# A change to a kernel

A Trainium2 kernel in raw Bass. Each change is traced through the code before it is run; then its result is given, and at the end why.

## The inputs

The reference program's inputs, by name, type and shape:

~~~text
x: float32 [2500, 512]
src: int32 [40000]
dst: int32 [40000]
L0_gnn_W: float32 [512, 512]
L0_gnn_b_w: float32 [512]
L0_gnn_a: float32 [1024]
L0_gnn_b_a: float32 []
L0_ffn_Wg: float32 [512, 8]
L0_ffn_bg: float32 [8]
L0_ffn_W1: float32 [8, 512, 256]
L0_ffn_b1: float32 [8, 256]
L0_ffn_W2: float32 [8, 256, 512]
L0_ffn_b2: float32 [8, 512]
~~~

## The kernel

This version passes the check below. Parts that the changes do not touch are left out, as marked.

~~~python
from contextlib import ExitStack
import concourse.bass as bass
from concourse import mybir
P = 128
F32 = mybir.dt.float32
F32R = mybir.dt.float32r
BF16 = mybir.dt.bfloat16
I32 = mybir.dt.int32
I16 = mybir.dt.int16
ALU = mybir.AluOpType
ACT = mybir.ActivationFunctionType
AX = mybir.AxisListType
# ... lines 13 to 15 left out
def gnn_moe_kernel(nc, E, x, x_cols, src, dst, dst_groups, gnn_W, gnn_b_w, gnn_a, gnn_b_a, Wg, bg, W1, b1, W2, b2, out):
    N, D = x.shape
    KT = D // P
    NT = -(-N // P)
    LAST = N - (NT - 1) * P
    NTN = NT * P
# ... lines 22 to 24 left out
    U = 4
    NG = -(-CH // GC)
    GC_LAST = CH - GC * (NG - 1)
    NGR = -(-NG // RING) * RING
    SR = U
    BACK = 2
    HD = D // 2
    HALF = HD + 1
# ... lines 33 to 38 stand in the diff
    ITEMS = 2 * NT
    TILES = (2 * N + NX * (P - 1)) // P
    ROUNDS = -(-TILES // 4)
    ROUNDS_MIN = -(-(-(-2 * N // P)) // 4)
    YR = 4
# ... lines 44 to 50 stand in the diff
        def sem(name):
            return ctx.enter_context(nc.semaphore(name))
        rden = sb("rden", [P, NT], F32)
        ident = sb("ident", [P, P], F32)
        stats = sb("stats", [P, 2, 2, 6], F32)
        mv = sb("mv", [P, 2, 2, 2], F32)
        std = sb("std", [P, 2, 2], F32)
        rstd = sb("rstd", [P, 2, 2], F32)
        shift = sb("shift", [P, 2, 2], F32)
# ... lines 60 to 65 stand in the diff
            for k in shape[1:]:
                n *= k
            return -(-n * (2 if dt in (BF16, I16) else 4) // 32) * 32
        def sg(name, shape, dt, into=None):
            top[0] += size(shape, dt)
            return (into or ctx).enter_context(nc.sbuf_tensor(name, shape, dt))
        def reach(name, end, into=None):
            if end > top[0]:
                sg(name, [P, (end - top[0]) // 4], F32, into)
            assert top[0] <= end
        first = ctx.enter_context(ExitStack())
        acc = sg("acc", [P, NT + 1, 2, HALF], F32, first)
        x_all = sg("x_all", [P, NT, D], F32, first)
        ring = top[0]
        layer = ctx.enter_context(ExitStack())
        sg("two_slots", [P, 2 * GC, ROW], F32, layer)
# ... lines 82 to 87 stand in the diff
        rows = sg("rows", [P, RING, GC, ROW], F32, first)
        assert layer_end <= top[0]
        before = top[0]
        E1 = sg("E1", [P, 3, GC, P], F32, first)
        E2x = sg("E2x", [P, 3, GC, P], F32, first)
        Wt = sg("Wt", [P, 3, GC, P], F32, first)
        S = sg("S", [P, SR + 1, GC, P], F32, first)
        after = top[0]
# ... lines 96 to 105 left out
        win_n = sg("win_n", [1, 3, NG], F32, first)
        zero_r = sg("zero_r", [1, NG], F32, first)
        win_w = sg("win_w", [1, 2, NGR + BACK], F32, first)
        s_dot = sg("s_dot", [P, 2, 2, 2], F32, first)
        s_dst = sg("s_dst", [P, NT], F32, first)
        cst2 = sg("cst2", [P, 2], F32, first)
        first.close()
# ... lines 113 to 120 stand in the diff
        bw_b = sg("bw_b", [P, D], F32, layer)
        assert top[0] <= after
        layer.close()
        top[0] = 0
        W2_hi = sg("W2_hi", [P, NX, HF, D], F32R)
        xg = sg("xg", [P, YR, D], F32)
        reach("gap1", size(acc.shape, F32))
        layer = ctx.enter_context(ExitStack())
        hot_r = sg("hot_r", [P, ITEMS, P], BF16, layer)
        reach("y_and_y_b", size(acc.shape, F32) + size([P, YR + 2, D], F32), layer)
        hot_v = sg("hot_v", [P, 2, ITEMS, TILES], BF16, layer)
        reach("hidden", size(acc.shape, F32) + size([P, YR + 8, D], F32), layer)
        hot_p = sg("hot_p", [P, 3, ITEMS, TILES], BF16, layer)
        hot_t = sg("hot_t", [P, ITEMS, TILES], BF16, layer)
        layer.close()
        hot_end, top[0] = top[0], size(acc.shape, F32)
        y = sg("y", [P, YR, D], F32)
        y_b = sg("y_b", [P, 2, D], F32)
        xgT = sg("xgT", [P, 2, KT * P], F32)
# ... lines 140 to 143 left out
        assert hot_end <= top[0]
        minus_i = sg("minus_i", [P, P], F32R)
        W1_e = sg("W1_e", [P, NX, KT, F], F32)
        W2_e = sg("W2_e", [P, NX, HF, D], F32)
# ... lines 148 to 156 left out
        layer = ctx.enter_context(ExitStack())
        second = top[0]
        xn2 = sg("xn2", [P, 2, 2, D], F32, layer)
        xnT = sg("xnT", [P, 2, KT, 2, P], F32, layer)
        layer.close()
        top[0] = second
        b2_b = sg("b2_b", [P, NX, D], F32)
        logT = sg("logT", [NX, 2, 2 * P], F32)
        Wg_sb = sg("Wg_sb", [P, KT, NX], F32)
# ... lines 166 to 199 left out
        begun = sg("begun", [1, 4 * ROUNDS, NX], F32)
        first_tile = sg("first_tile", [1, 4 * ROUNDS], F32)
        turn = sg("turn", [1, YR], I32)
        adds_i = sg("adds_i", [1, 4 * ROUNDS, YR], I32)
        adds_f = sg("adds_f", [1, 4 * ROUNDS, YR], F32)
        place_i = sg("place_i", [1, YR], I32)
        pair = [ctx.enter_context(nc.psum_tensor(f"ps{i}", [P, 2, 512], F32)) for i in range(4)]
# ... lines 207 to 213 stand in the diff
        ps_E2, ps_id = ps[6].rearrange("p (c n) -> p c n", c=GC), ps[7][:, 0:3 * HP]
        ps_logT = [ps[6], ps[7]]
        ps_logit, ps_sum, ps_inv, ps_share = ps[4], ps[5], ps[6], ps[7]
        ps_lo = [ps[2], ps[3]]
        ps_x, ps_hT, ps_hid, ps_y = ps[0], ps[1], [ps[2], ps[3]], [ps[4], ps[5]]
        def halves(ap):
            return ap.rearrange("p (a d) -> p a d", a=2)
        def x_of(t):
# ... lines 222 to 236 stand in the diff
        st_row = [[sem(f"st_row{s}{j}") for j in range(2)] for s in range(2)]
        got = [sem(f"got{r}") for r in range(RING)]
        exp_ok, id_ok = sem("exp_ok"), sem("id_ok")
        max_ok = [sem("max_ok0"), sem("max_ok1")]
        S_ok, agg_ok = sem("S_ok"), sem("agg_ok")
        xexp_ok, xmax_ok, xS_ok, xagg_ok = (sem(n) for n in ("xexp_ok", "xmax_ok", "xS_ok", "xagg_ok"))
        acc_ok, added, xadded, odd_ok = sem("acc_ok"), sem("added"), sem("xadded"), sem("odd_ok")
        st_xn = [[sem(f"st_xn_{s}{j}") for j in range(2)] for s in range(2)]
        ld_b = sem("ld_b")
        ld_late, ld_W1 = sem("ld_late"), sem("ld_W1")
        ld_W2 = [sem(f"ld_W2_{e}") for e in range(NX)]
        W2_hi_ok, W2_lo_ps, W2_lo_ok, hidT_lo = sem("W2_hi_ok"), sem("W2_lo_ps"), sem("W2_lo_ok"), sem("hidT_lo")
        minus_ok = sem("minus_ok")
        x1_ok, stats2_ok, aggr2_ok, std2_ok, rstd2_ok, xn2_ok = (sem(n) for n in (
            "x1_ok", "stats2_ok", "aggr2_ok", "std2_ok", "rstd2_ok", "xn2_ok"))
        xnT_ps, xnT_ok, logT_ps, logT_ok, logit_ps = (sem(n) for n in (
            "xnT_ps", "xnT_ok", "logT_ps", "logT_ok", "logit_ps"))
        shift_ok, exp2_ok, cnt_ok, cnt_ps = sem("shift_ok"), sem("exp2_ok"), sem("cnt_ok"), sem("cnt_ps")
        hot_v_ok, hot_ok, hot_p_ok = sem("hot_v_ok"), sem("hot_ok"), sem("hot_p_ok")
        inv_ps, share_ps, src_ok, routed = sem("inv_ps"), sem("share_ps"), sem("src_ok"), sem("routed")
        consts_ok, share_ok = sem("consts_ok"), sem("share_ok")
        st_x1 = sem("st_x1")
        gi_ok, si_ok = sem("gi_ok"), sem("si_ok")
        got_x = [sem(f"got_x{r}") for r in range(YR)]
        put_y = [sem(f"put_y{r}") for r in range(YR)]
# ... lines 262 to 268 stand in the diff
            return nc.s_assert_within(eng.snap(reg), 0, NX - 1,
                                      skip_runtime_bounds_check_because="the table's words are built so")
        def over_steps(eng, step):
            for u in range(4):
                step(u, u % 2)
            with eng.Fori(2, NT // 4 - 1) as i:
                for s in range(2):
                    step(2 * i + s, s)
            for u in range(NT // 2 - 2, NT // 2 + 2):
                step(u, u % 2)
        def over_tiles(eng, regs, step):
            def some(i, n, at):
                if regs:
                    experts(eng, regs[0:n + 1], i)
                for k in range(n):
                    step(at + k, i + k, regs[k + 1] if regs else None, regs[k] if regs else None,
# ... lines 285 to 287 left out
            n_rounds = rounds_in(eng)
            with eng.Fori(2, n_rounds) as b:
                some(4 * b, 4, 4)
            if regs:
                experts(eng, regs[0:3], 4 * n_rounds)
            for k in range(2):
                step(k, 4 * n_rounds + k, regs[k + 1] if regs else None, regs[k] if regs else None,
                     (False, k == 0, True))
            return n_rounds
        def slot_count(m, r):
            return 16 * (m // YR) + 16 if isinstance(m, int) else 4 * (m - r % YR) + 16
# ... lines 299 to 304 left out
        def window_words(eng, regs, i, back=0, each=RING):
            eng.load(regs, window[0:1, bass.ds(each * i + BACK - back, len(regs))])
# ... lines 307 to 310 left out
            return field(word, 0, 63, NW - 1)
        def extra_in(word):
            return field(word, 6, 31, NT - 1)
        def before_in(word):
            return field(word, 11, 4095, NG * NT)
        def window_of(value):
            return nc.s_assert_within(value, 0, NW - 1, skip_runtime_bounds_check_because="a window of the nodes")
# ... lines 318 to 366 stand in the diff
            sp.wait_ge(win_ok, 2)
            sp.wait_ge(row_ok, NT)
            sp.wait_ge(s_ok, NT // 2)
            def store_xn(u, s):
                for j in range(2):
                    sp.wait_ge(xn2_ok, 2 * u + j + 1)
                    sp.dma_start(xn_table[bass.ds((2 * u + j) * P, P), :], xn2[:, s, j, :]).then_inc(st_xn[s][j], 16)
            def load_W1(e):
                sp.dma_start(W1_e[:, bass.ds(e, 1), :, :].rearrange("p e k f -> p (e k) f"),
                             W1.rearrange("e (k p) f -> p e k f", p=P)[:, bass.ds(e, 1)]
# ... lines 377 to 379 left out
            def x_step(u, s):
                sp.wait_ge(x1_ok, 2 * u + 2)
                for j in range(2):
                    sp.dma_start(halves(result[bass.ds((2 * u + j) * P, P), :]), features(2 * u + j)).then_inc(st_x1, 16)
# ... lines 384 to 387 left out
            with sp.Fori(0, NX // 2) as i:
# ... lines 389 to 394 left out
            with sp.Fori(0, NX) as e:
# ... lines 396 to 398 left out
            for s in range(2):
                for j in range(2):
                    sp.wait_ge(st_xn[s][j], 16 * NT // 4)
            sp.wait_ge(logT_ps, NT // 2)
            sp.dma_start(b2_b[:, :, :].rearrange("p e d -> p (e d)"),
                         b2.rearrange("e d -> (e d)").partition_broadcast(P)).then_inc(ld_b, 16)
            sp.wait_ge(routed, 1)
# ... lines 406 to 413 stand in the diff
            nc.gpsimd.memset(rows[:, 0:2, :, ROW - 1:ROW], 0.0).then_inc(pads, 1)
            nc.gpsimd.memset(x_all[:, NT - 1, :], 0.0).then_inc(x_pad, 1)
            nc.gpsimd.memset(ident[:, :], 0.0).then_inc(zeros_ok, 1)
            pool.wait_ge(zeros_ok, 1)
            nc.gpsimd.affine_select(out=ident[:, :], in_=ident[:, :], compare_op=ALU.not_equal, fill=1.0, base=0,
                                    pattern=[[-1, P]], channel_multiplier=1).then_inc(ident_ok, 1)
            nc.gpsimd.iota(ring_id[:, 0:P], pattern=[[1, P]], base=0, channel_multiplier=0)
            nc.gpsimd.iota(ring_id[:, P:3 * HP], pattern=[[1, HP]], base=0, channel_multiplier=0)
            nc.gpsimd.iota(base[:, :], pattern=[[HP, NW]], base=0, channel_multiplier=0)
            nc.gpsimd.memset(sdst_w[:, NW - 1, 0:HP], 0.0)
# ... lines 424 to 430 stand in the diff
            m.then_inc(ids_ok, 1)
            def gather(g):
                if g >= RING - 1:
                    pool.wait_ge(agg_ok, g - RING + 2)
                for c in range(GC if g < NG - 1 else GC_LAST):
                    nc.gpsimd.indirect_dma_start(
                        out=rows[:, g % RING, c, :], out_offset=None, in_=table,
                        in_offset=bass.IndirectOffsetOnAxis(ap=srcT[:, GC * g + c:GC * g + c + 1], axis=0))\
# ... lines 439 to 453 left out
            nc.gpsimd.iota(beyond_i[:, :], pattern=[[0, ROUNDS], [P, YR]], base=NTN, channel_multiplier=1)
# ... lines 455 to 459 left out
            nc.gpsimd.iota(dst_row[:, 0:4 * ROUNDS], pattern=[[0, ROUNDS], [P, YR]], base=NTN, channel_multiplier=1)
            nc.gpsimd.iota(dst_row[:, 4 * ROUNDS:], pattern=[[0, 1]], base=NTN, channel_multiplier=1)
# ... lines 462 to 467 left out
            nc.gpsimd.affine_select(out=valid[:, :, :], in_=valid[:, :, :], compare_op=ALU.is_ge, fill=0.0,
                                    base=N - 1, pattern=[[0, 2], [-P, NT]], channel_multiplier=-1)\
                .then_inc(consts_ok, 1)
            def copy_gi(i, r):
                nc.gpsimd.tensor_copy(gi[:, r, :], src_row[:, bass.ds(i, 1)]).then_inc(gi_ok, 1)
            def copy_si(i, r):
                nc.gpsimd.tensor_copy(si[:, r, :], dst_row[:, bass.ds(i, 1)]).then_inc(si_ok, 1)
            words = [pool.alloc_register(f"pool_need{k}") for k in range(YR)]
            def needs(i):
                pool.load(words, need[0:1, bass.ds(i, YR)])
# ... lines 478 to 480 left out
            def row_step(i, r, has_gather=True):
                peeled = isinstance(i, int)
                has_add = not (peeled and i < LAG)
                def wait_to_add():
                    counts = adds_needed((r - LAG) % YR)
                    pool.wait_ge(y_ok, i - LAG + 1)
                    for k in range(YR):
                        pool.wait_ge(put_y[k], counts[k])
                    pool.sem_inc(add_free, 1)
# ... lines 490 to 499 left out
                if not (peeled and i + 1 < LAG):
                    if not (peeled and i + 1 - LAG < YR):
                        pool.wait_ge(put_y[(r + 1 - LAG) % YR], slot_count(i + 1 - LAG, r + 1 - LAG))
# ... lines 503 to 505 left out
                if has_gather:
                    nc.gpsimd.indirect_dma_start(
                        out=xg[:, r, :], out_offset=None, in_=xn_table,
                        in_offset=bass.IndirectOffsetOnAxis(ap=gi[:, r, :], axis=0)).then_inc(got_x[r], 16)
# ... lines 510 to 514 left out
                if has_add:
                    nc.gpsimd.indirect_dma_start(
                        out=result, out_offset=bass.IndirectOffsetOnAxis(ap=si[:, (r - LAG) % YR, :], axis=0),
                        in_=y[:, (r - LAG) % YR, :], in_offset=None, compute_op=ALU.add)\
                        .then_inc(put_y[(r - LAG) % YR], 16)
            pool.wait_ge(x1_ok, NT)
            for r in range(YR):
                nc.gpsimd.dma_start(halves(result[NTN + r * P:NTN + (r + 1) * P, :]), features(NT - 1))\
                    .then_inc(put_y[r], 16)
# ... lines 524 to 527 left out
            pool.wait_ge(st_x1, 16 * NT)
# ... lines 529 to 534 left out
            n_rounds = rounds_in(pool)
            with pool.Fori(2, n_rounds) as b:
                for r in range(YR):
                    row_step(YR * b + r, r)
            for k in range(LAG):
                row_step(YR * n_rounds + k, k % YR, has_gather=False)
        @block.tensor
        def _(pe):
            regs = [pe.alloc_register(f"pe_window{k}") for k in range(RING)]
            def products(u, s, first):
                pe.wait_ge(xT_lo, u + 1)
                three = [(0, 0), (1, 0), (0, 1)]
                for j in range(2):
# ... lines 548 to 550 left out
                    for k in range(KT):
                        for a, b in three:
                            m = pe.matmul(ps_h[s][j][:, :], xT[:, s, a, k, j * P:(j + 1) * P], Wb[:, b, k, :],
                                          start=(n == 0), stop=(n == 3 * KT - 1))
# ... lines 555 to 558 left out
            for k in range(KT):
                m = pe.matmul(ps_mean[:, :], mean_w[:, :], Wf[:, k, :], start=(k == 0), stop=(k == KT - 1))
            m.then_inc(mean_ps, 1)
            pe.wait_ge(W_ok, 1)
            products(0, 0, True)
            products(1, 1, True)
            with pe.Fori(1, NT // 4 - 1) as i:
                products(2 * i, 0, False)
                products(2 * i + 1, 1, False)
# ... lines 568 to 573 stand in the diff
            products(NT // 2 - 1, 1, False)
            pe.wait_ge(xT_lo, NT // 2)
            pe.wait_ge(row_ok, NT - 2)
            for b in range(len(ps_d)):
                last = b == len(ps_d) - 1
                pe.wait_ge(s_dst_ok, NT // 2 if last else NT // 2 - 1)
                if last:
# ... lines 581 to 591 left out
            def group(g, r, i, chunks=GC):
                pe.wait_ge(S_ok, g + 1)
                if not (isinstance(g, int) and g < 2):
# ... lines 595 to 598 left out
                with pe.If(extra > 0):
                    before = pe.snap(before_in(word))
                    with pe.Fori(0, extra) as n:
# ... lines 602 to 611 left out
            with pe.Fori(1, NG // RING) as i:
# ... lines 613 to 618 left out
            def normal_T(u, s):
                for j in range(2):
                    pe.wait_ge(xn2_ok, 2 * u + j + 1)
                    if j == 0 and not (isinstance(u, int) and u < 2):
                        pe.wait_ge(xnT_ok, u - 1)
                    for k in range(KT):
                        m = pe.transpose(psT[s][j][:, k * P:(k + 1) * P], xn2[:, s, j, k * P:(k + 1) * P], ident[:, :])
                m.then_inc(xnT_ps, 1)
            def logits(u, s):
                pe.wait_ge(xnT_ok, u + 1)
                if not (isinstance(u, int) and u < 2):
                    pe.wait_ge(logT_ok, u - 1)
                for k in range(KT):
                    m = pe.matmul(ps_logT[s][0:NX, 0:2 * P], Wg_sb[:, k, :],
                                  xnT[:, s, k, :, :].rearrange("p j n -> p (j n)"), start=(k == 0), stop=(k == KT - 1))
                m.then_inc(logT_ps, 1)
            def logits_of_nodes(u, s):
                pe.wait_ge(logT_ok, u + 1)
                for j in range(2):
                    m = pe.matmul(ps_logit[:, bass.ds((2 * u + j) * NX, NX)], logT[:, s, j * P:(j + 1) * P],
                                  ident[0:NX, 0:NX], start=True, stop=True)
                m.then_inc(logit_ps, 1)
            def route_step(u, s):
                peeled = isinstance(u, int)
# ... lines 643 to 684 left out
            def tile_step(i, n, e_mid, e_old, parts):
                s, r, peeled = i % 2, i % YR, isinstance(n, int)
# ... lines 687 to 694 left out
                if new:
# ... lines 696 to 698 left out
                    for k in range(KT):
# ... lines 700 to 703 left out
                if mid:
# ... lines 705 to 708 left out
                    for k in range(KT):
                        m = pe.matmul(ps_hid[1 - s][:, 0:F], xgT[:, 1 - s, k * P:(k + 1) * P],
                                      W1_e[:, bass.ds(e, 1), k, :].rearrange("p e f -> p (e f)"),
                                      start=(k == 0), stop=(k == KT - 1))
# ... lines 713 to 715 left out
                if old:
# ... lines 717 to 720 left out
                    terms = [(k, a, W) for W in (W2_hi, W2_e.bitcast(F32R)) for a in range(2) for k in range(HF)
                             if not (a == 1 and W is not W2_hi)]
                    for c, (k, a, W) in enumerate(terms):
                        m = pe.matmul(ps_y[s][:, :], hidT[:, s, a, k * P:(k + 1) * P],
                                      W[:, bass.ds(e, 1), k, :].rearrange("p e d -> p (e d)"),
                                      start=(c == 0), stop=(c == len(terms) - 1))
                    m.then_inc(y_ps, 1)
            def tile_count(n, i):
                return 16 * (n // YR + 1) if isinstance(n, int) else 4 * (n - i % YR) + 16
            shares(0)
            pe.wait_ge(routed, 1)
            pe.wait_ge(ld_W1, 16 * NX)
            pe.wait_ge(W2_lo_ok, HF * NX)
            pe_experts = [pe.alloc_register(f"pe_expert{k}") for k in range(5)]
            over_tiles(pe, pe_experts, tile_step)
        @block.scalar
# ... lines 737 to 750 stand in the diff
                act.wait_ge(Wc_ok, k + 1)
                nc.scalar.activation(Wb[:, 0, k, :], Wf[:, k, :], ACT.Copy).then_inc(W_hi, 1)
            high_xT(1, 1)
            std_of(1, 1)
            def scores(u, s, i):
                if not (isinstance(u, int) and u < 2):
                    for j in range(2):
                        act.wait_ge(st_row[s][j], 16 * i)
                act.wait_ge(dot_ok, 4 * u + 4)
                for k, scale in enumerate((1.0, SLOPE)):
                    m = nc.scalar.activation(rows[:, s, 0:2, S_SRC + k:S_SRC + k + 1], s_dot[:, s, 0, :].unsqueeze(2),
                                             ACT.Identity, bias=cst2[:, k:k + 1], scale=scale)
                m.then_inc(s_ok, 1)
                nc.scalar.activation(s_dst[:, bass.ds(2 * u, 2)], s_dot[:, s, 1, :], ACT.Copy).then_inc(s_dst_ok, 1)
            def step(u, s, i, ahead):
                if ahead > 1:
                    high_xT(u + 2, s)
# ... lines 768 to 783 stand in the diff
                n = min(4, NT - 4 * b) * P
                nc.scalar.activation(sdst_w[:, 8 * b:8 * b + 2 * n // P:2, :],
                                     ps_d[b][:, 0:n].rearrange("p (t n) -> p t n", n=P), ACT.Copy).then_inc(d_ok, 1)
            def weights(q, r, w, n=GC):
                low = E2x[:, 0, :, :] if q == 2 else ps_E2
                for k, (e, scale) in enumerate(((E1[:, q, :, :], 1.0), (low, SLOPE))):
                    for c in range(n):
                        bias = rows[:, r, c, S_SRC + k:S_SRC + k + 1]
                        m = nc.scalar.activation(e[:, c, :], sdst_w[:, bass.ds(w, 1), :].rearrange("p w n -> p (w n)"), ACT.Exp,
                                                 bias=bias, scale=scale)
                return m
            def extras(r, chunks):
                word = act.snap(regs[r])
                extra = act.snap(extra_in(word))
                with act.If(extra > 0):
                    w, before = act.snap(window_in(word)), act.snap(before_in(word))
                    with act.Fori(0, extra) as n:
# ... lines 801 to 810 left out
            act.wait_ge(cst_ok, 1)
            nc.scalar.activation(spare[:, 2:3], cst2[:, 0:1], ACT.Exp)
            with act.Fori(0, NG // RING) as i:
# ... lines 814 to 819 left out
            def std2_of(u, s):
                act.wait_ge(aggr2_ok, u + 1)
                nc.scalar.activation(std[:, s, :], mv[:, s, :, 1], ACT.Sqrt, bias=eps[:, :]).then_inc(std2_ok, 1)
            def xn_of(u, s):
                act.wait_ge(rstd2_ok, 2 * u + 2)
                for j in range(2):
                    if not (isinstance(u, int) and u < 2):
                        if j == 0:
                            act.wait_ge(xnT_ps, u - 1)
                        act.wait_ge(st_xn[s][j], 16 * (u // 2) if isinstance(u, int) else u * 8 - 8 * s)
                    nc.scalar.activation(halves(xn2[:, s, j, :]), features(2 * u + j), ACT.Identity,
                                         bias=shift[:, s, j:j + 1], scale=rstd[:, s, j:j + 1]).then_inc(xn2_ok, 1)
            def xnT_of(u, s):
                act.wait_ge(xnT_ps, u + 1)
                if not (isinstance(u, int) and u < 2):
                    act.wait_ge(logT_ps, u - 1)
                for j in range(2):
                    m = nc.scalar.activation(xnT[:, s, :, j, :], psT[s][j].rearrange("p (k n) -> p k n", k=KT), ACT.Copy)
                m.then_inc(xnT_ok, 1)
            def logT_of(u, s):
                act.wait_ge(logT_ps, u + 1)
                if not (isinstance(u, int) and u < 2):
                    act.wait_ge(logit_ps, u - 1)
                nc.scalar.activation(logT[:, s, :], ps_logT[s][0:NX, 0:2 * P], ACT.Identity, bias=bg_c[:, :])\
                    .then_inc(logT_ok, 1)
            def route_step(u, s):
                peeled = isinstance(u, int)
# ... lines 847 to 860 left out
            def share_of(m, r):
                if not (isinstance(m, int) and m < YR):
                    act.wait_ge(put_y[r], slot_count(m, r))
                act.wait_ge(yb_ok, m + 1)
                nc.scalar.activation(y[:, r, :], y_b[:, r % 2, :], ACT.Copy, scale=share[:, bass.ds(m, 1)])\
                    .then_inc(y_ok, 1)
            def tile_step(i, n, _, __, parts):
                s, peeled = i % 2, isinstance(n, int)
                new, mid, old = parts
                if old:
# ... lines 871 to 873 left out
                    nc.scalar.activation(hidT[:, s, 0, :], ps_hT[:, 0:F], ACT.Copy).then_inc(hidT_ok, 1)
                if new:
# ... lines 876 to 878 left out
                    nc.scalar.activation(xgT[:, s, :], ps_x[:, :], ACT.Copy).then_inc(x_ok, 1)
# ... lines 880 to 888 left out
            act.wait_ge(st_x1, 16 * NT)
            nc.scalar.activation(minus_i[:, :], ident[:, :], ACT.Copy, scale=-1.0).then_inc(minus_ok, 1)
            def W2_low(e):
                for k in range(HF):
                    act.wait_ge(W2_lo_ps, HF * e + k + 1)
                    nc.scalar.activation(W2_e[:, e, k, :].bitcast(F32R), ps_lo[k][:, :], ACT.Copy).then_inc(W2_lo_ok, 1)
            for e in range(NX):
                act.wait_ge(ld_W2[e], 16)
                nc.scalar.activation(W2_hi[:, e, :, :], W2_e[:, e, :, :], ACT.Copy).then_inc(W2_hi_ok, 1)
                if e:
                    W2_low(e - 1)
            W2_low(NX - 1)
            nc.scalar.activation(spare[:, 2:3], eps[:, :], ACT.Gelu_apprx_tanh)
# ... lines 902 to 911 stand in the diff
            n_dv = [0]
            def link(ins):
                n_dv[0] += 1
                ins.then_inc(dv, 1)
                dve.wait_ge(dv, n_dv[0])
            nc.vector.memset(zero_r[:, :], 0.0)
# ... lines 918 to 932 stand in the diff
            def node_rows(u, s, i):
                for j in range(2):
                    dve.wait_ge(h_ps, 2 * u + j + 1)
                    if not (isinstance(u, int) and u < 2):
                        dve.wait_ge(st_row[s][j], 16 * i)
                    if j == 0:
                        dve.wait_ge(rstd_ok, u + 1)
                    nc.vector.scalar_tensor_tensor(out=halves(rows[:, s, j, 0:2 * HALF])[:, :, 0:HD], in0=halves(ps_h[s][j]),
                                                   scalar=rstd[:, s, j:j + 1], in1=halves(bw_b[:, :]),
                                                   op0=ALU.mult, op1=ALU.add).then_inc(row_ok, 1)
                    dve.wait_ge(row_ok, 2 * u + j + 1)
                    if j == 0 and not (isinstance(u, int) and u < 2):
                        dve.wait_ge(s_dst_ok, u - 1)
                    for k in range(2):
                        nc.vector.tensor_tensor_reduce(
                            halves(junk[:, 2 * k + j, :]), halves(rows[:, s, j, 0:2 * HALF])[:, :, 0:HD],
# ... lines 949 to 955 stand in the diff
            for k in range(KT):
# ... lines 957 to 963 stand in the diff
            dve.wait_ge(cst_ok, 1)
            dve.wait_ge(ld_edge, 48)
            for k in range(2):
                m = nc.vector.tensor_reduce(group_mm[0:NG, k:k + 1], dst_g[0:NG, :], AX.X, (ALU.min, ALU.max)[k])
            m.then_inc(mm_ok, 1)
# ... lines 969 to 986 stand in the diff
            link(nc.vector.tensor_single_scalar(win_i[:, :, :], win_i[:, :, :], HP.bit_length() - 1, ALU.arith_shift_right))
            link(nc.vector.tensor_single_scalar(win_i[:, 0, :], win_i[:, 0, :], NW - 2, ALU.min))
            link(nc.vector.tensor_tensor(win_i[:, 1, :], win_i[:, 1, :], win_i[:, 0, :], ALU.subtract))
            link(nc.vector.tensor_single_scalar(win_i[:, 1, :], win_i[:, 1, :], 1, ALU.arith_shift_right))
            link(nc.vector.tensor_copy(win_n[:, 0, :], win_i[:, 1, :]))
            link(nc.vector.tensor_tensor_scan(win_n[:, 1, :], win_n[:, 0, :], zero_r[:, :], 0.0, ALU.add, ALU.add))
            link(nc.vector.memset(win_w[:, :, :], 0.0))
# ... lines 994 to 1001 left out
            def lanes(k, g, w):
                return nc.vector.tensor_tensor(lane[:, k, :], dstT[:, bass.ds(GC * g, GC)],
                                               base[:, bass.ds(w, 1)].to_broadcast([P, GC]), ALU.subtract)
            def masked(q, k, w, n=GC):
                turn_of = dve.snap((w & 1) * HP)
                for c in range(n):
                    m = nc.vector.scalar_tensor_tensor(
                        out=S[:, k, c, :], in0=ps_id[:, bass.ds(turn_of, P)], scalar=lane[:, k, c:c + 1],
                        in1=Wt[:, q, c, :], op0=ALU.is_equal, op1=ALU.mult)
                return m
            def add(q, w, count):
                for part, tile in ((slice(HP, P), w >> 1), (slice(0, HP), (w + 1) >> 1)):
                    a = acc[part, bass.ds(tile, 1), :, :].rearrange("p t a d -> p (t a) d")
                    m = nc.vector.tensor_tensor(a, a, ps_agg[q][part, :, 0:HALF], ALU.add)
                m.then_inc(count, 1)
            def settle(sem_, at):
                dve.wait_ge(sem_, at)
                nc.vector.memset(spare[:, 0:1], 0.0)
# ... lines 1020 to 1026 left out
            def add_extra(n_added, w, at):
                if n_added is not None:
# ... lines 1029 to 1034 left out
            def extras(g, n_added, word, chunks):
                extra = dve.snap(extra_in(word))
                with dve.If(extra > 0):
# ... lines 1038 to 1040 left out
                    with dve.If(extra > 1):
                        with dve.Fori(1, extra) as n:
# ... lines 1043 to 1078 left out
            with dve.Fori(1, NG // U) as i:
# ... lines 1080 to 1095 left out
            nc.vector.memset(spare[:, 0:1], 0.0).then_inc(acc_ok, 1)
            def x1_of(u, s):
                for j in range(2):
                    a = features(2 * u + j)
                    nc.vector.scalar_tensor_tensor(out=a, in0=a, scalar=rden[:, bass.ds(2 * u + j, 1)],
                                                   in1=halves(x_of(2 * u + j)), op0=ALU.mult, op1=ALU.add).then_inc(x1_ok, 1)
                dve.wait_ge(x1_ok, 2 * u + 2)
                nc.vector.memset(spare[:, 0:1], 0.0)
                for j in range(2):
                    a = features(2 * u + j)
                    m = nc.vector.bn_stats(stats[:, s, j, :], a)
                m.then_inc(stats2_ok, 1)
                if not (isinstance(u, int) and u < 2):
                    dve.wait_ge(rstd2_ok, 2 * u - 2)
                dve.wait_ge(stats2_ok, u + 1)
                nc.vector.memset(spare[:, 1:2], 0.0)
                for j in range(2):
                    m = nc.vector.bn_aggr(mv[:, s, j, :], stats[:, s, j, :])
                m.then_inc(aggr2_ok, 1)
            def normal2(u, s):
                dve.wait_ge(std2_ok, u + 1)
                if not (isinstance(u, int) and u < 2):
                    dve.wait_ge(xn2_ok, 2 * u - 2)
                nc.vector.reciprocal(rstd[:, s, :], std[:, s, :]).then_inc(rstd2_ok, 1)
                dve.wait_ge(rstd2_ok, 2 * u + 1)
                nc.vector.scalar_tensor_tensor(out=shift[:, s, :], in0=mv[:, s, :, 0], scalar=-1.0, in1=rstd[:, s, :],
# ... lines 1122 to 1129 left out
            with dve.Fori(1, NT // 4 - 1) as i:
# ... lines 1131 to 1215 left out
            V.memset(spare[:, 0:1], 0.0).then_inc(routed, 1)
# ... lines 1217 to 1246 left out
            def tile_step(i, n, e_mid, e_old, parts):
                s, peeled = i % 2, isinstance(n, int)
# ... lines 1249 to 1255 left out
                if mid:
# ... lines 1257 to 1260 left out
                    nc.vector.tensor_tensor(hid[:, 1 - s, :], ps_hid[1 - s][:, 0:F],
                                            b1_b[:, bass.ds(e, 1), :].rearrange("p e f -> p (e f)"), ALU.add)\
# ... lines 1263 to 1265 left out
                if old:
# ... lines 1267 to 1270 left out
                    nc.vector.tensor_tensor(y_b[:, s, :], ps_y[s][:, :],
                                            b2_b[:, bass.ds(e, 1), :].rearrange("p e d -> p (e d)"), ALU.add)\
# ... lines 1273 to 1275 left out
_INS = ["x", "x_cols", "src", "dst", "dst_groups", "L0_gnn_W", "L0_gnn_b_w", "L0_gnn_a", "L0_gnn_b_a", "L0_ffn_Wg",
        "L0_ffn_bg", "L0_ffn_W1", "L0_ffn_b1", "L0_ffn_W2", "L0_ffn_b2"]
def kernel(**inputs):
    import numpy as _np
    import concourse.bacc as _bacc
    from concourse import mybir as _mybir
    from concourse.bass_utils import run_bass_kernel_spmd as _run
    nc = _bacc.Bacc("TRN2", target_bir_lowering=False, num_devices=1)
    arrays, args = {}, []
    laid = {name: _np.asarray(a) for name, a in inputs.items()}
    n, d = laid["x"].shape
    edges = laid["src"].shape[0]
    x_rows = _np.zeros((-(-n // 256) * 256, d), laid["x"].dtype)
    x_rows[0:n] = laid["x"]
    laid["x_cols"] = x_rows.reshape(-1, 256, d // 128, 128).transpose(0, 3, 2, 1).reshape(-1, 128, 2 * d)
    groups = -(-edges // 512)
    src_p, dst_p = _np.zeros(groups * 512, _np.int32), _np.full(groups * 512, 4095, _np.float32)
    src_p[0:edges], dst_p[0:edges] = laid["src"], laid["dst"]
    laid["src"], laid["dst"], laid["dst_groups"] = (
        src_p.reshape(-1, 128).T, dst_p.reshape(-1, 128).T, dst_p.reshape(-1, 512))
    for name in _INS:
        a = _np.ascontiguousarray(laid[name])
        if a.ndim == 0:
# ... lines 1299 to 1306 stand in the diff
~~~

## The check

Each version is built for the chip and then run in the instruction-level simulator with its race detector on. The run must end, and the outputs must be finite and agree with the reference within bounds. A version can fail by a data race, a semaphore race, a deadlock, NaN or inf, wrong values, a read of memory that it has not written, or a refusal by the build. The simulator fills memory that was never written with NaN and refuses most reads of bytes that still belong to an earlier tile.

## Change 1, to the kernel above

~~~diff
--- before.py
+++ after.py
@@ -33,6 +33,7 @@
     ROW = 2 * HALF + 2
     ONE, S_SRC = HD, 2 * HALF - 1
     HP = P // 2
+    AHEAD = 4
     NW = 2 * NT
     NX, F = W1.shape[0], W1.shape[2]
     HF = F // P
@@ -44,7 +45,8 @@
     LAG = YR + 2
     table = nc.dram_tensor("node_table", [NTN, ROW], F32).ap()
     xn_table = nc.dram_tensor("xn_table", [NTN, D], F32).ap()
-    result = nc.dram_tensor("result", [NTN + YR * P, D], F32).ap()
+    result = out
+    assert result.shape[0] == NTN + YR * P
     with ExitStack() as ctx:
         def sb(name, shape, dt):
             return ctx.enter_context(nc.sbuf_tensor(name, shape, dt))
@@ -60,6 +62,8 @@
         spare = sb("spare", [P, 3], F32)
         start = sb("start", [P, 5], F32)
         eps = sb("eps", [P, 1], F32)
+        moments = sb("moments", [P, 2, 2, 2], F32)
+        minus_mean = sb("minus_mean", [P, 2, 2], F32)
         top = [0]
         def size(shape, dt):
             n = 1
@@ -82,6 +86,7 @@
         xT = sg("xT", [P, 2, 2, KT, 2 * P], F32R, layer)
         Wb = sg("Wb", [P, 2, KT, D], F32R, layer)
         Wf = sg("Wf", [P, KT, D], F32, layer)
+        junk = sg("junk", [P, 4, D], F32, layer)
         layer_end = top[0]
         layer.close()
         top[0] = ring
@@ -113,8 +118,7 @@
         top[0] = 0
         layer = ctx.enter_context(ExitStack())
         sg("edges_and_ring", [P, before // 4], F32, layer)
-        junk = sg("junk", [P, 4, D], F32, layer)
-        xf = sg("xf", [P, 2, KT, 2 * P], F32, layer)
+        xf = sg("xf", [P, AHEAD, KT, 2 * P], F32, layer)
         dst_g = sg("dst_g", [P, GC * P], F32, layer)
         mean_w = sg("mean_w", [P, P], F32, layer)
         a_b = sg("a_b", [P, 2, D], F32, layer)
@@ -207,7 +211,7 @@
         ps = [pair[i // 2][:, i % 2, :] for i in range(8)]
         psT = [[ps[2 * s], ps[2 * s + 1]] for s in range(2)]
         ps_h = [[ps[4], ps[5]], [ps[6], ps[7]]]
-        ps_mean = ps[0]
+        ps_mean, ps_junk = ps[0], ps[1:3]
         ps_d = [ps[3], ps[2], ps[4], ps[5], ps[7]]
         assert 4 * len(ps_d) - 4 <= NT - 2 and NT <= 4 * len(ps_d)
         ps_agg = pair[0:3]
@@ -222,15 +226,15 @@
             return x_all[:, bass.ds(t, 1), :].rearrange("p t d -> p (t d)")
         def features(t):
             return acc[:, bass.ds(t, 1), :, 0:HD].rearrange("p t a d -> p (t a) d")
-        ld_x = [[sem(f"ld_x{s}{j}") for j in range(2)] for s in range(2)]
+        ld_x = [[sem(f"ld_x{s}{j}") for j in range(2)] for s in range(AHEAD)]
         ld_W, ld_edge, ld_par = sem("ld_W"), sem("ld_edge"), sem("ld_par")
         x_pad, pads, ident_ok, ids_ok, zeros_ok = sem("x_pad"), sem("pads"), sem("ident_ok"), sem("ids_ok"), sem("zeros_ok")
         dv = sem("dv_setup")
         W_hi, W_ok, cst_ok, mean_w_ok, mean_ps, Wc_ok = (sem(n) for n in (
             "W_hi", "W_ok", "cst_ok", "mean_w_ok", "mean_ps", "Wc_ok"))
-        ld_xT = [sem("ld_xT0"), sem("ld_xT1")]
+        ld_xT = [sem(f"ld_xT{s}") for s in range(AHEAD)]
         mm_ps, win_ok, mm_ok = sem("mm_ps"), sem("win_ok"), sem("mm_ok")
-        bn_ok, stats_ok, std_ok, rstd_ok = (sem(n) for n in ("bn_ok", "stats_ok", "std_ok", "rstd_ok"))
+        stats_ok, std_ok, rstd_ok = (sem(n) for n in ("stats_ok", "std_ok", "rstd_ok"))
         xT_hi, xT_lo = sem("xT_hi"), sem("xT_lo")
         h_ps, row_ok, d_ps, d_ok = (sem(n) for n in ("h_ps", "row_ok", "d_ps", "d_ok"))
         dot_ok, s_ok, s_dst_ok = sem("dot_ok"), sem("s_ok"), sem("s_dst_ok")
@@ -262,7 +266,7 @@
         need_ok, add_free = sem("need_ok"), sem("add_free")
         x_ps, x_ok, hid_ps, hid_ok, gelu_ok, hidT_ps, hidT_ok, y_ps, yb_ok, y_ok = (sem(n) for n in (
             "x_ps", "x_ok", "hid_ps", "hid_ok", "gelu_ok", "hidT_ps", "hidT_ok", "y_ps", "yb_ok", "y_ok"))
-        st_out = sem("st_out")
+        all_in = sem("all_in")
         def experts(eng, regs, i):
             eng.load(regs, expert_of[0:1, bass.ds(i, len(regs))])
         def expert_in(eng, reg):
@@ -318,49 +322,41 @@
         block = ctx.enter_context(nc.Block())
         @block.sync
         def _(sp):
-            def load_x(u, s, j):
-                if u is not None:
-                    tile = x[0:(NT - 1) * P, :].rearrange("(t p) d -> t p d", p=P)[bass.ds(2 * u + j, 1)]
-                    sp.dma_start(x_all[:, bass.ds(2 * u + j, 1), :].rearrange("p t d -> p (t d)"),
-                                 tile.rearrange("t p d -> (t p) d")).then_inc(ld_x[s][j], 16)
-                else:
-                    sp.wait_ge(x_pad, 1)
-                    sp.dma_start(x_all[0:LAST, NT - 1, :], x[(NT - 1) * P:N, :]).then_inc(ld_x[s][j], 16)
+            def load_x(u):
+                for j in range(2):
+                    t = 2 * u + j
+                    if t < NT - 1:
+                        sp.dma_start(x_all[:, t, :], x[t * P:(t + 1) * P, :]).then_inc(ld_x[u % AHEAD][j], 16)
+                    else:
+                        sp.wait_ge(x_pad, 1)
+                        sp.dma_start(x_all[0:LAST, t, :], x[t * P:N, :]).then_inc(ld_x[u % AHEAD][j], 16)
             def store_rows(u, s, i):
                 sp.wait_ge(s_ok, u + 1)
                 for j in range(2):
                     sp.wait_ge(row_ok, 2 * u + j + 1)
                     sp.dma_start(table[bass.ds((2 * u + j) * P, P), :], rows[:, s, j, :])\
                         .then_inc(st_row[s][j], 16)
-            def load_xT(u, s):
-                sp.dma_start(xf[:, s, :, :].rearrange("p k n -> p (k n)"),
-                             x_cols[bass.ds(u, 1)].rearrange("u p c -> (u p) c")).then_inc(ld_xT[s], 16)
+            def load_xT(u):
+                sp.dma_start(xf[:, u % AHEAD, :, :].rearrange("p k n -> p (k n)"), x_cols[u]).then_inc(ld_xT[u % AHEAD], 16)
             sp.dma_start(Wf[:, :, :], gnn_W.rearrange("(k p) n -> p k n", p=P)).then_inc(ld_W, 16)
-            load_xT(0, 0)
-            load_x(0, 0, 0)
-            load_x(0, 0, 1)
-            load_xT(1, 1)
-            load_x(1, 1, 0)
-            load_x(1, 1, 1)
+            for u in range(2):
+                load_xT(u)
+                load_x(u)
             sp.dma_start(bw_b[:, :], gnn_b_w.partition_broadcast(P)).then_inc(ld_par, 16)
             sp.dma_start(a_b[:, :, :].rearrange("p a d -> p (a d)"), gnn_a.partition_broadcast(P)).then_inc(ld_par, 16)
             sp.dma_start(ba_b[:, :], gnn_b_a.partition_broadcast(P)).then_inc(ld_par, 16)
             sp.dma_start(dst_g[0:NG, :], dst_groups[:, :]).then_inc(ld_edge, 16)
             sp.dma_start(srcT[:, :], src[:, :]).then_inc(ld_edge, 16)
             sp.dma_start(dstT[:, :], dst[:, :]).then_inc(ld_edge, 16)
-            def load_ahead(u, s, last=False):
-                sp.wait_ge(xT_lo, u - 1)
-                load_xT(u, s)
-                sp.wait_ge(stats_ok, u - 1)
-                for j in range(2):
-                    load_x(*((None, s, j) if last and j == 1 else (u, s, j)))
-            load_ahead(2, 0)
-            with sp.Fori(0, 3) as i:
-                for s in range(2):
-                    load_ahead(2 * i + s + 3, 1 - s)
-                    store_rows(2 * i + s, s, i)
-            load_ahead(9, 1, True)
-            for u in range(6, NT // 2):
+            for u in range(2, AHEAD):
+                load_xT(u)
+                load_x(u)
+            for u in range(NT // 2):
+                if u + AHEAD < NT // 2:
+                    sp.wait_ge(xT_lo, u + 1)
+                    load_xT(u + AHEAD)
+                    sp.wait_ge(std_ok, u + 1)
+                    load_x(u + AHEAD)
                 store_rows(u, u % 2, u // 2)
             sp.wait_ge(d_ok, len(ps_d))
             sp.wait_ge(cst_ok, 1)
@@ -406,8 +402,9 @@
             n_rounds = rounds_in(sp)
             for r in range(YR):
                 sp.wait_ge(put_y[r], 16 * n_rounds + 16)
-            sp.dma_start(out[0:N // 2, :], result[0:N // 2, :]).then_inc(st_out, 16)
-            sp.wait_ge(st_out, 32)
+            sp.sem_inc(all_in, 1)
+            sp.wait_ge(st_x1, 16 * NT)
+            sp.wait_ge(all_in, 1)
         @block.gpsimd
         def _(pool):
             nc.gpsimd.memset(rows[:, 0:2, :, ONE:ONE + 1], 1.0)
@@ -424,7 +421,7 @@
             for u in range(NT // 2):
                 pool.wait_ge(xT_hi, u + 1)
                 nc.gpsimd.tensor_tensor(xT[:, u % 2, 1, :, :].rearrange("p k n -> p (k n)"),
-                                        xf[:, u % 2, :, :].rearrange("p k n -> p (k n)"),
+                                        xf[:, u % AHEAD, :, :].rearrange("p k n -> p (k n)"),
                                         xT[:, u % 2, 0, :, :].rearrange("p k n -> p (k n)").bitcast(F32), ALU.subtract)\
                     .then_inc(xT_lo, 1)
                 m = nc.gpsimd.memset(acc[:, 2 * u:(2 * u + 2 if u < NT // 2 - 1 else NT + 1), :, :], 0.0)
@@ -568,6 +565,7 @@
             products(NT // 2 - 2, 0, False)
             pe.wait_ge(ident_ok, 1)
             pe.wait_ge(mm_ok, 1)
+            pe.wait_ge(std_ok, NT // 2)
             for k in range(2):
                 m = pe.transpose(psT[0][k][0:1, 0:NG], group_mm[0:NG, k:k + 1], ident[0:NG, 0:NG])
             m.then_inc(mm_ps, 1)
@@ -737,14 +735,29 @@
         def _(act):
             regs = [act.alloc_register(f"act_window{k}") for k in range(RING)]
             def std_of(u, s):
-                act.wait_ge(stats_ok, u + 1)
-                nc.scalar.activation(std[:, s, :], mv[:, s, :, 1], ACT.Sqrt, bias=eps[:, :]).then_inc(std_ok, 1)
+                for j in range(2):
+                    act.wait_ge(ld_x[u % AHEAD][j], 16 * (u // AHEAD) + 16)
+                    nc.scalar.activation(ps_junk[j][:, :], x_of(2 * u + j), ACT.Copy, accum_out=moments[:, s, 0, j:j + 1])\
+                        .then_inc(stats_ok, 1)
+                act.wait_ge(stats_ok, 5 * u + 2)
+                nc.scalar.activation(minus_mean[:, s, :], moments[:, s, 0, :], ACT.Copy, scale=-1.0 / D).then_inc(stats_ok, 1)
+                act.wait_ge(stats_ok, 5 * u + 3)
+                for j in range(2):
+                    nc.scalar.activation(ps_junk[j][:, :], x_of(2 * u + j), ACT.Square, bias=minus_mean[:, s, j:j + 1],
+                                         accum_out=moments[:, s, 1, j:j + 1]).then_inc(stats_ok, 1)
+                act.wait_ge(stats_ok, 5 * u + 5)
+                if u >= 2:
+                    act.wait_ge(rstd_ok, u - 1)
+                else:
+                    act.wait_ge(dv, 1)
+                nc.scalar.activation(std[:, s, :], moments[:, s, 1, :], ACT.Sqrt, bias=eps[:, :], scale=1.0 / D)\
+                    .then_inc(std_ok, 1)
             def high_xT(u, s):
-                act.wait_ge(ld_xT[s], 16 * (u // 2) + 16 if isinstance(u, int) else u * 8 + 16 - 8 * s)
-                if not (isinstance(u, int) and u < 2):
+                act.wait_ge(ld_xT[u % AHEAD], 16 * (u // AHEAD) + 16)
+                if u >= 2:
                     act.wait_ge(h_ps, 2 * u - 2)
                 nc.scalar.activation(xT[:, s, 0, :, :].rearrange("p k n -> p (k n)"),
-                                     xf[:, s, :, :].rearrange("p k n -> p (k n)"), ACT.Copy).then_inc(xT_hi, 1)
+                                     xf[:, u % AHEAD, :, :].rearrange("p k n -> p (k n)"), ACT.Copy).then_inc(xT_hi, 1)
             high_xT(0, 0)
             std_of(0, 0)
             for k in range(KT):
@@ -768,16 +781,10 @@
                     std_of(u + 2, s)
                 if not (isinstance(u, int) and u < 1):
                     scores(u - 1, 1 - s, i)
-            step(0, 0, 0, 2)
-            act.wait_ge(cst_ok, 1)
-            step(1, 1, 0, 2)
-            step(2, 0, 0, 2)
-            with act.Fori(1, NT // 4 - 2) as i:
-                step(2 * i + 1, 1, i, 2)
-                step(2 * i + 2, 0, i, 2)
-            step(NT // 2 - 3, 1, NT // 4 - 2, 2)
-            step(NT // 2 - 2, 0, NT // 4 - 2, 1)
-            scores(NT // 2 - 2, 0, NT // 4 - 1)
+            for u in range(NT // 2):
+                if u == 1:
+                    act.wait_ge(cst_ok, 1)
+                step(u, u % 2, (u - 1) // 2, 2 if u + 2 < NT // 2 else 0)
             scores(NT // 2 - 1, 1, NT // 4 - 1)
             for b in range(len(ps_d)):
                 act.wait_ge(d_ps, b + 1)
@@ -902,10 +909,6 @@
             act.wait_ge(routed, 1)
             n_rounds = over_tiles(act, None, tile_step)
             share_of(4 * n_rounds - 1, YR - 1)
-            for r in range(YR):
-                act.wait_ge(put_y[r], 16 * n_rounds + 16)
-            act.dma_start(out[N // 2:N, :], result[N // 2:N, :]).then_inc(st_out, 16)
-            act.wait_ge(st_out, 32)
         @block.vector
         def _(dve):
             regs = [dve.alloc_register(f"dve_window{k}") for k in range(U + BACK)]
@@ -918,15 +921,6 @@
             for k, count_ in enumerate((max_ok[0], max_ok[1], xmax_ok, xS_ok)):
                 nc.vector.memset(start[:, k:k + 1], 0.0).then_inc(count_, 1)
             link(nc.vector.memset(eps[:, :], EPS))
-            def normal(u, s):
-                for j in range(2):
-                    dve.wait_ge(ld_x[s][j], 16 * (u // 2 + 1) if isinstance(u, int) else u * 8 + 16 - 8 * s)
-                    nc.vector.bn_stats(stats[:, s, j, :], x_of(2 * u + j)).then_inc(bn_ok, 1)
-                dve.wait_ge(bn_ok, 2 * u + 2)
-                nc.vector.memset(spare[:, s:s + 1], 0.0)
-                for j in range(2):
-                    m = nc.vector.bn_aggr(mv[:, s, j, :], stats[:, s, j, :])
-                m.then_inc(stats_ok, 1)
             def rstd_of(u, s):
                 dve.wait_ge(std_ok, u + 1)
                 nc.vector.reciprocal(rstd[:, s, :], std[:, s, :]).then_inc(rstd_ok, 1)
@@ -949,7 +943,6 @@
                             halves(a_b[:, 1 - k, :]), 1.0, 0.0, ALU.mult, ALU.add,
                             s_dot[:, s, k, j:j + 1]).then_inc(dot_ok, 1)
             nc.vector.memset(mean_w[:, :], 1.0 / D).then_inc(mean_w_ok, 1)
-            normal(0, 0)
             dve.wait_ge(mean_ps, 1)
             for k in range(KT):
                 nc.vector.tensor_tensor(Wf[:, k, :], Wf[:, k, :], ps_mean[:, :], ALU.subtract).then_inc(Wc_ok, 1)
@@ -957,7 +950,6 @@
                 dve.wait_ge(W_hi, k + 1)
                 m = nc.vector.tensor_tensor(Wb[:, 1, k, :], Wf[:, k, :], Wb[:, 0, k, :].bitcast(F32), ALU.subtract)
             m.then_inc(W_ok, 1)
-            normal(1, 1)
             dve.wait_ge(ld_par, 48)
             nc.vector.tensor_copy(cst2[:, 0:1], ba_b[:, :])
             nc.vector.tensor_scalar(cst2[:, 1:2], ba_b[:, :], SLOPE, None, ALU.mult).then_inc(cst_ok, 1)
@@ -969,18 +961,9 @@
             dve.wait_ge(pads, 1)
             def step(u, s, i, ahead):
                 rstd_of(u, s)
-                if ahead > 1:
-                    normal(u + 2, s)
                 node_rows(u, s, i)
-            step(0, 0, 0, 2)
-            step(1, 1, 0, 2)
-            step(2, 0, 1, 2)
-            with dve.Fori(1, NT // 4 - 2) as i:
-                step(2 * i + 1, 1, i, 2)
-                step(2 * i + 2, 0, i + 1, 2)
-            step(NT // 2 - 3, 1, NT // 4 - 2, 2)
-            step(NT // 2 - 2, 0, NT // 4 - 1, 1)
-            step(NT // 2 - 1, 1, NT // 4 - 1, 0)
+            for u in range(NT // 2):
+                step(u, u % 2, u // 2, 2 if u + 2 < NT // 2 else 0)
             dve.wait_ge(mm_ps, 1)
             for k in range(2):
                 link(nc.vector.tensor_scalar(win_i[:, k, :], psT[0][k][0:1, 0:NG], float(N - 1), None, ALU.min))
@@ -1299,8 +1282,8 @@
             a = a.reshape(1)
         arrays[f"in_{name}_dram"] = a
         args.append(nc.dram_tensor(f"in_{name}_dram", a.shape, _mybir.dt.from_np(a.dtype), kind="ExternalInput").ap())
-    shape = _np.shape(inputs["x"])
-    args.append(nc.dram_tensor("out_0_dram", shape, _mybir.dt.float32, kind="ExternalOutput").ap())
+    rows_out = -(-n // P) * P + 4 * P
+    args.append(nc.dram_tensor("out_0_dram", (rows_out, d), _mybir.dt.float32, kind="ExternalOutput").ap())
     gnn_moe_kernel(nc, edges, *args)
     r = _run(nc, [arrays], core_ids=[0])
-    return r.results[0]["out_0_dram"]
+    return r.results[0]["out_0_dram"][0:n]
~~~

### Trace

1. Hunks in order.
 - `AHEAD = 4`.
 - `result = out`, with an assert on rows.
 - New SBUF `moments` and `minus_mean`.
 - `junk` moves from the after-`before` region into the `two_slots`/`xT`/`Wb`/`Wf` layer, ahead of `layer_end`; `xf` grows from 2 to 4 slots.
 - `ps_junk = ps[1:3]`.
 - Semaphores `ld_x` and `ld_xT` get 4 slots; `bn_ok` and `st_out` go; `all_in` is new.
 - The sync loads are unrolled, and the final copy to `out` is removed.
 - Pool reads `xf[:, u % AHEAD]`.
 - PE gains `pe.wait_ge(std_ok, NT // 2)` before the `psT[0]` transposes.
 - ScalarE computes the moments, with junk output in PSUM banks 1 and 2.
 - VectorE loses `normal`; its loops are unrolled.
 - The host allocates `rows_out` and slices `[0:n]`.

2. Sizes. `load_ahead(9, 1, True)` was the last load, so NT // 2 = 10 and NT = 20. The old Fori(0, 3) loaded u = 3..8 and stored u = 0..5, then stored u = 6..9, which agrees. D fits 512 columns; KT = D/128 and `ps_x[:, :]` feeds KT*P columns, so D = 512 and KT = 4 are likely.

3. Output shape. `rows_out = -(-n // P) * P + 4 * P` equals NTN + YR*P with YR = 4, so the assert holds. `result` rows N..NTN and the pad rows are written by `x_step` and the pool DMAs. The host keeps `[0:n]`. Does an unseen line still use `st_out`? The old code printed all its increments and waits: 16 + 16 against 32. All are removed.

4. Kernel end. SP waits for each `put_y[r]` at 16*n_rounds + 16, the value both engines used before, then `sp.sem_inc(all_in, 1)` and `sp.wait_ge(all_in, 1)`. `st_x1` reaches 16*NT through `x_step` (NT DMAs of 16). These waits are satisfiable. One incrementer sits ahead of the wait on the same queue, so no other increment can meet it. Accumulating DMAs into `result` were already ordered against the x1 stores by `pool.wait_ge(st_x1, 16 * NT)`. Writing an ExternalOutput in place of an internal tensor changes no order.

5. Space. `xf` grows by 2 slots: KT * 256 * 4 bytes = 4096 each, 8192 more. `junk` leaves that region: 4 * 512 * 4 = 8192 less. The later `assert top[0] <= after` sees the same total. `layer_end` rises by 8192; `assert layer_end <= top[0]` compares it with ring + `rows`. The layer holds `two_slots` (2*GC*ROW*4), `xT` (2*2*4*256*4 = 16384), `Wb` (2*4*512*4 = 16384), `Wf` 8192, `junk` 8192. With HALF = 257, ROW = 516 and GC = 4, `rows` is RING*8256 and `two_slots` 16512, so layer = 65664 and RING >= 8 gives 66048. RING is in left-out lines; NG // RING and `GC = 4` (groups of 512) do not fix it. If RING were 8, the margin would be 384 bytes. The old layer was 57472, which at RING = 7 gives 57792, and `U = 4`. The sum cannot be formed from printed lines. `moments` and `minus_mean` add 48 bytes before padding.

6. Does `junk` in its new place collide with `rows`? `junk` now overlaps later ring slots, which gathers write. Gathers read `table`, so they need the table stores, which wait on `s_ok`, after `dot_ok`, after all `junk` writes. The first pool gather's wait is not printed, but the same layer already holds `Wb` and `xT`, whose last reads precede `h_ps` and hence `row_ok`. `junk` is written after `row_ok` by VectorE; is it ordered? The table rows of the last pair go out only after `s_ok` NT//2, which needs `dot_ok` 4u+4, the completion of the junk writers. A gather needing all of `table` needs those stores. The chain holds provided the gather awaits `st_row`. `memset(rows[:, 0:2, :, ...])` touches only slots 0 and 1, i.e. `two_slots`.

7. PSUM banks for `ps_junk`: banks 1 and 2, with ScalarE writing fp32 in 512 columns. ps_mean is bank 0, `ps_h` banks 4..7. Who else uses 1 and 2 in that period? `psT[0] = [ps[0], ps[1]]` transposes of `group_mm` sit behind the new `pe.wait_ge(std_ok, NT // 2)`; the Square writes precede `std_ok` of u = 9. `ps_d[1] = ps[2]` is written after `pe.wait_ge(row_ok, NT - 2)` and, later in PE order, after that std wait. Ordered by the same line. `ps_id` is bank 7 and `ps_agg` comes later.

8. Deadlock through the new PE wait. It precedes `products(NT // 2 - 1, ...)`. `std_ok` 10 needs ScalarE's step(7): `high_xT(9)`, `std_of(9)`, then `scores(6)`. `high_xT(9)` waits `h_ps` 16, which is products 0..7. products(8) was issued before the wait. `std_of(9)` waits `rstd_ok` 8, given by VectorE step(7), after node_rows(6), needing `h_ps` 14. No cycle. products(8) itself needs `xT_lo` 9, whose `xT_hi` 9 comes in ScalarE step(6), before 7.

9. ScalarE step order. step(u) does `high_xT(u+2)`, `std_of(u+2)`, `scores(u-1)`. For step(8) and step(9), ahead = 0: `scores(7)`, `scores(8)`, then `scores(9)`. `scores(u-1, 1-s, i)` gets i = (u-1)//2: score v waits `st_row[v%2]` at 16*(v//2), the count of earlier stores to the slot. At v = 2 that is 16, at v = 9 the explicit NT//4 - 1 = 4, and 9//2 = 4; NT//4 = 5. Correct. VectorE's node_rows passes i = u//2; u = 2 gives 16, right as well. The first `cst_ok` wait at u = 1 precedes `scores(0)`.

10. `std_of` with numbers: u = 0: two Copies give `stats_ok` 2, minus_mean after wait 2 gives 3, two Squares after wait 3 give 5, Sqrt after wait 5. u = 1: thresholds 7, 8, 10. All on ScalarE in order; 5u counts match. No other waiter on `stats_ok` remains printed: SP's moved to `std_ok`. Variance: sum of (x - mean)^2 / D + eps, as bn_aggr gives. Activation Copy with accum_out and scale is a ScalarE function. Is `moments` slot s reused safely? Its writes for u+2 come after u's Sqrt was issued on ScalarE; Sqrt's read of `moments[s,1]` against a later Square write is a WAR on one engine, ordered by the `stats_ok` waits between them. `minus_mean` is written in [s], after Squares that completed at `stats_ok` 5u+5.

11. PSUM WAW on `ps_junk[j]`: Copy j then Square j, separated by wait 5u+3. Next u's Copy comes after wait 5u+5. Ordered. Does accum_out accumulate onto earlier values? The Trainium skill says the accumulator adds the results along the free dim; each instruction writes its own output.

12. `std` slot write: u >= 2 waits `rstd_ok` u-1, the reciprocal of u-2. `rstd_ok` increments once per u in `rstd_of`. VectorE's `rstd` write for u = 2 against slot readers is VectorE order only: node_rows(0) read `rstd[:, 0]`, and `row_ok` waits covered it. `act.wait_ge(dv, 1)` for eps: is eps the first `link`? The sequence is memset zero_r, unseen line(s) none, `start` memsets, then `link(eps)`; from the diff, the def of link is followed directly by these, with eps the first visible link. `dv` 1 is met by it alone; later links wait in turn, so `dv` is a monotone one-engine counter.

13. Loads. SP: u = 0..3 preloaded, each semaphore `ld_x[u % 4][j]` at 16. For u = 0: waits `xT_lo` 1, loads xf slot 0 for u = 4. `xT_lo` u+1 is the pool subtract's completion, and it waited `xT_hi`, so both readers of the slot are done. `load_x(4)` goes to its own `x_all[:, 8]`; std_ok 1 orders the semaphore: wait 16 was passed on ScalarE before it. Threshold for u = 4 is 32. But who else waits on `ld_x`? `x_of` readers in `x1_of` are downstream of `row_ok`. `ld_xT` reuse: wait 16 by ScalarE precedes `xT_hi`. u = 5 is the last loader (5 + 4 = 9); t = 19 takes the `x_pad` branch. `x_pad` comes early on the pool queue.

14. SP progress: `store_rows(u)` waits `s_ok` u+1. At u = 0 SP needs `s_ok` 1, given by ScalarE step(1) after `high_xT(3)` and `std_of(3)`, both preloaded. At u = 3, before load 7 it needs store_rows(2): `s_ok` 3 comes in step(3), after `high_xT(5)`; load 5 was issued at u = 1. Step(5) needs load 7, issued at u = 3, before store 3. No cycle. `std_ok` u+1 is produced far ahead.

15. Startup: VectorE now goes mean_w, `mean_ps`, `Wc_ok`, `W_hi`, `W_ok`. ScalarE does high_xT(0), std_of(0), then `W_hi`, `high_xT(1)`, `std_of(1)`; `std_of(0)` needs only `dv` and loads. No cycle. VectorE's RAW of `Wf` against `wait_ge(W_hi)` is unchanged. `normal`'s removal also removes the `spare` memsets, `bn_ok` and the `ld_x` waits on VectorE. Later x_all reads by `x1_of` follow `rstd_ok`-path waits on `std_ok` 10, which follows all loads. `stats` and `mv` are next written in `x1_of`, without an earlier user. In `std2_of`, `std` is written after aggr2; the last `rstd_of` read precedes that on VectorE.

16. `rstd_of` reads `std` after `std_ok`; SP's and PE's waits on `std_ok` need only counts, since one engine increments it. `ps_mean` bank 0 is read by VectorE while ScalarE writes banks 1 and 2: different banks.

17. Weighing. No printed line yields a race, cycle or stale read. The riskiest new access is ScalarE's junk writes to banks 1 and 2 against PE's `psT[0]` transposes and `ps_d[1]`, closed by `pe.wait_ge(std_ok, NT // 2)`. The residual doubt is `layer_end <= top[0]` with RING unseen. The forecast is a pass.

Verdict before the run: it passes the check (chance of passing: 77 in 100).

### Result

The version passed the check. It also gave the right result on a Trainium2 chip.

## Why change 1 passed

A near version failed with a data race:

~~~text
PsumBankConflict: PSUM bank conflict (core 0): PE WRITE(ps0) and the earlier Activation WRITE(ps0) both use PSUM bank 1, partitions 0-31, and nothing orders them: the earlier instruction is Activation instruction #87 and engine PE is only synchronized with Activation instructions through #76.
Prior Instruction I-4907 : ACT Activation wait:S[ld_x10]>=48 out=[dt.float32@ps0_set+512:[[1024, 128], [1, 512]], dt.float32@moments_set+4:[[8, 128], [1, 1]]] in=[dt.float32@x_all_set+9216:[[10240, 128], [1, 512]], 0, 1, 0] func=ActivationFunctionType.Copy  update:S[stats_ok]++1
[cut]
~~~

From that version to this one:

~~~diff
--- before.py
+++ after.py
@@ -566,4 +566,5 @@
             pe.wait_ge(ident_ok, 1)
             pe.wait_ge(mm_ok, 1)
+            pe.wait_ge(std_ok, NT // 2)
             for k in range(2):
                 m = pe.transpose(psT[0][k][0:1, 0:NG], group_mm[0:NG, k:k + 1], ident[0:NG, 0:NG])
~~~

The easiest place to break is PSUM bank 1. The change makes ScalarE write its discarded elementwise output to `ps_junk = ps[1:3]`, while PE transposes `group_mm` into `psT[0]`, that is `ps[0]` and `ps[1]`. The kernel before the change took these statistics with `bn_stats` on VectorE into SBUF, so ScalarE had no such writes.

The line that keeps it right is `pe.wait_ge(std_ok, NT // 2)`. `std_ok` 10 comes from the Sqrt for u = 9, issued after `act.wait_ge(stats_ok, 5 * u + 5)`, so every Copy and Square has completed.

The near version lacks only that line. Its message names the Copy with `ld_x10` >= 48 and `x_all_set+9216`: u = 9, t = 18, bank 1, Activation #87. The PE side is likely the k = 1 transpose. The other waits fall short: `mm_ok` comes before VectorE's steps, and `products(8)` needs `xT_lo` 9, hence `high_xT(8)`. Counting on from that as #76: six instructions of `std_of(8)`, three of `scores(5)`, `high_xT(9)`, then the Copy, #87.

The rule comes from the message. The Trainium skill's PSUM page agrees: two engines in one bank and quadrant must be ordered. The near version on a chip: not run.

The trace in hindsight. The forecast was right. Step 7 decided it, naming the added PE wait as what orders `ps_junk` against the `psT[0]` transposes; step 8 showed that this wait closes no cycle, and its counts (`h_ps` 16, `rstd_ok` 8, `xT_lo` 9) recount correctly. 

The message's access pattern of `x_all` (512 columns read, a row step of 10240) confirms D = 512 and NT = 20 in step 2. Step 5 rested on the left-out RING: the build's pass settles `layer_end <= top[0]`, and since 7 slots give 57792 against 65664, RING is at least 8 if GC is 4. Step 6 rested on the gather's unseen wait; the simulator pass shows no race there. Step 11's per-instruction `accum_out` is supported by the right result.

To carry over. When a change gives an engine a scratch output in PSUM, list every other user of those banks and find a wait that covers the last scratch write, not merely an earlier instruction of that engine.
